# A change to a kernel

A Trainium2 kernel in Tile. Each change is traced through the code before it is run; then its result is given, and at the end why.

## The inputs

From the reference program:

~~~python
kernel_name = 'mk_decoder_preln_d4_seqx_r8_0f6668'
~~~

The reference program's inputs, by name, type and shape:

~~~text
x: float32 [64, 64, 128]
ctx_1024: float32 [64, 64, 128]
L0_attn_Wq: float32 [128, 128]
L0_attn_Wk: float32 [128, 128]
L0_attn_Wv: float32 [128, 128]
L0_attn_Wo: float32 [128, 128]
L0_attn_lq1: float32 [8]
L0_attn_lk1: float32 [8]
L0_attn_lq2: float32 [8]
L0_attn_lk2: float32 [8]
L0_attn_ln_g: float32 [16]
L0_attn_ln_b: float32 [16]
L0_ffn_q_node_w: float32 [15, 128]
L0_ffn_q_node_b: float32 [15]
L0_ffn_q_w1: float32 [16, 128, 64]
L0_ffn_q_b1: float32 [16, 64]
L0_ffn_q_w2: float32 [16, 64, 128]
L0_ffn_q_b2: float32 [16, 128]
L0_ffn_k_node_w: float32 [15, 128]
L0_ffn_k_node_b: float32 [15]
L0_ffn_k_w1: float32 [16, 128, 64]
L0_ffn_k_b1: float32 [16, 64]
L0_ffn_k_w2: float32 [16, 64, 128]
L0_ffn_k_b2: float32 [16, 128]
L0_ffn_v_node_w: float32 [15, 128]
L0_ffn_v_node_b: float32 [15]
L0_ffn_v_w1: float32 [16, 128, 64]
L0_ffn_v_b1: float32 [16, 64]
L0_ffn_v_w2: float32 [16, 64, 128]
L0_ffn_v_b2: float32 [16, 128]
L1_attn_Wqkv: float32 [128, 384]
L1_attn_bqkv: float32 [384]
L1_attn_Wout: float32 [128, 128]
L1_attn_bout: float32 [128]
L1_xattn_q_w: float32 [128, 128]
L1_xattn_k_w: float32 [128, 128]
L1_xattn_norm_w: float32 [128]
L1_xattn_gate_w: float32 [128, 128]
L1_xattn_gate_b: float32 [128]
L1_ffn_gate_w: float32 [128, 8]
L1_ffn_gate_b: float32 [8]
L1_ffn_sh_w1: float32 [128, 512]
L1_ffn_sh_b1: float32 [512]
L1_ffn_sh_w2: float32 [512, 128]
L1_ffn_sh_b2: float32 [128]
L1_ffn_ew1: float32 [8, 128, 512]
L1_ffn_eb1: float32 [8, 512]
L1_ffn_ew2: float32 [8, 512, 128]
L1_ffn_eb2: float32 [8, 128]
L2_attn_attention_mask: int32 [4, 512]
L2_attn_Wq: float32 [128, 128]
L2_attn_bq: float32 [128]
L2_attn_Wqa: float32 [128, 128]
L2_attn_bqa: float32 [128]
L2_attn_Wk: float32 [128, 128]
L2_attn_bk: float32 [128]
L2_attn_Wka: float32 [128, 128]
L2_attn_bka: float32 [128]
L2_attn_Wv: float32 [128, 128]
L2_attn_bv: float32 [128]
L2_attn_gamma: float32 [128]
L2_attn_beta: float32 [128]
L2_xattn_wq: float32 [128, 128]
L2_xattn_bq: float32 [128]
L2_xattn_wk: float32 [128, 128]
L2_xattn_bk: float32 [128]
L2_xattn_wv: float32 [128, 128]
L2_xattn_bv: float32 [128]
L2_xattn_wo: float32 [128, 128]
L2_xattn_bo: float32 [128]
L2_ffn_W1: float32 [512, 128]
L2_ffn_b1: float32 [512]
L2_ffn_W2: float32 [128, 512]
L2_ffn_b2: float32 [128]
L3_attn_Wq: float32 [128, 128]
L3_attn_bq: float32 [128]
L3_attn_Wk: float32 [128, 128]
L3_attn_bk: float32 [128]
L3_attn_Wv: float32 [128, 128]
L3_attn_bv: float32 [128]
L3_attn_Wo: float32 [128, 128]
L3_attn_bo: float32 [128]
L3_attn_gamma: float32 [128]
L3_attn_beta: float32 [128]
L3_attn_rel_bias: float32 [16, 32, 32]
L3_xattn_wq: float32 [4, 32, 32]
L3_xattn_wk: float32 [4, 32, 32]
L3_xattn_wv: float32 [4, 32, 32]
L3_xattn_bq: float32 [128]
L3_xattn_bk: float32 [128]
L3_xattn_bv: float32 [128]
L3_ffn_wr: float32 [8, 128]
L3_ffn_w1: float32 [8, 128, 512]
L3_ffn_b1: float32 [8, 512]
L3_ffn_w2: float32 [8, 512, 128]
L3_ffn_b2: float32 [8, 128]
~~~

## The kernel

This version passes the check below. Parts that the changes do not touch are left out, as marked.

~~~python
import math
from contextlib import ExitStack
import numpy as np
import ml_dtypes
import concourse.bass as bass
import concourse.tile as tile
from concourse import mybir
from concourse._compat import with_exitstack
F32 = mybir.dt.float32
BF16 = mybir.dt.bfloat16
I32 = mybir.dt.int32
AF = mybir.ActivationFunctionType
ALU = mybir.AluOpType
AX = mybir.AxisListType
PSUM = bass.MemoryType.PSUM
DRAM = bass.MemoryType.DRAM
P = 128
D = 128
S = 64
NSEQ = 64
NT = NSEQ * S // P
TB = 4
NB = NT // TB
BT = TB * P
NEG = -1.0e30
BIG = 1.0e30
OFF = -(2.0 ** 100)
CAP = 1280
NE = 8
LAYERS = (
    "L0_attn", "L0_xattn", "L0_ffn", "L1_attn", "L1_xattn", "L1_ffn",
    "L2_attn", "L2_xattn", "L2_ffn", "L3_attn", "L3_xattn", "L3_ffn",
)
class Pinned:
    def __init__(self, nc, tc):
        self.nc, self.tc, self.last = nc, tc, {}
        self.done = len(nc.cur_bb.bb.instructions)
    def __call__(self):
        new = list(self.nc.cur_bb.bb.instructions)[self.done :]
        self.done += len(new)
        for i in new:
            last = self.last.get(i.engine)
            if last is not None:
                self.tc.add_manual_dep(
                    i, last, mybir.DependencyInfo(mybir.DependencyClass.NoSync, mybir.DependencyReason.DATA),
                    reason="program order",
                )
            self.last[i.engine] = i.name
class Attention:
    def __init__(self, dec, wk, un, one, n, w, kv="x", ln2=None, bq=None, bk=None, bv=None, bo=None, wo=True,
                 diff=None, bias=None, restricted=False):
        self.d, self.nc, self.c = dec, dec.nc, dec.c
        self.wk, self.un, self.one, self.n, self.w = wk, un, one, n, w
        self.own, self.ln2, self.bq, self.bk, self.bv, self.bo = kv == "x", ln2, bq, bk, bv, bo
# ... lines 55 to 84 stand in the diff
        for i in range(2):
            v = one.tile([P, 8, 8, 2, dv + 1], F32, name=f"vx{i}", tag=f"vx{i}{n}")
            nc.gpsimd.memset(v, 1.0)
            vc = v.rearrange("p b h s e -> p (b h) s e")
            for s in range(2):
                nc.gpsimd.tensor_scalar(
                    vc[:, :, s, dv : dv + 1], vc[:, :, s, dv : dv + 1], c["ms"][:, s : s + 1], None, ALU.mult,
                )
            self.vx.append(v)
    def state(self, blk):
        return self.st.setdefault(blk, {})
    def stats(self, blk):
        xn = self.wk.tile([P, TB, D], F32, name="xn")
        self.d.layernorm(self.d.x[blk], xn, apply=self.nc.gpsimd)
        self.state(blk)["xn"] = xn
    def stats2(self, blk):
        xm = self.wk.tile([P, TB, D], F32, name="xm")
        self.d.layernorm(self.st[blk]["xn"], xm, apply=self.nc.gpsimd)
        self.st[blk]["xn"] = xm
    def turned(self, blk):
        st = self.st[blk]
        xT = st["xT"] = self.wk.tile([P, BT], F32, name="xT")
        tp = self.d.flat(self.d.transposed(st.pop("xn")))
        if self.ln2 is not None:
            self.nc.scalar.activation(xT, tp, AF.Identity, bias=self.ln2[1], scale=self.ln2[0])
# ... lines 110 to 167 stand in the diff
        qT, kx = st["qT"], st["kx"]
        sc = st["sc", u] = self.d.pair()
        for pr in range(2):
            for gi in range(2):
                g = 2 * gp + gi
                rows = slice(32 * g, 32 * g + 32)
                for b in range(2):
                    at = ((2 * dp + pr) * 2 + b) * S
                    nc.tensor.matmul(
# ... lines 177 to 194 stand in the diff
        em = None
        if self.restricted:
            nc.vector.tensor_scalar_max(mx, mx, 0.0)
            em = self.un.tile([P, 16], F32, name="em", bufs=4)
        ex = self.un.tile([P, 16, S], F32, name="ex")
        nc.vector.tensor_tensor(ex, sv, self.d.bc(mx.unsqueeze(2), [P, 16, S]), ALU.subtract)
        nc.scalar.activation(ex, ex, AF.Exp)
        if self.restricted:
            nc.scalar.activation(em, mx, AF.Exp, scale=-1.0)
        st["ex", u], st["em", u] = ex, em
    def turn(self, blk, u):
        st = self.st[blk]
        ex = st.pop(("ex", u))
        pT = st["pT", u] = self.un.tile([P, 2, TB, P], F32, name="pT")
        ev = ex.rearrange("p (g q h) k -> p g q (h k)", g=2, h=2)
        for gi in range(2):
            self.nc.scalar.copy(pT[:, gi], self.d.transposed(ev[:, gi]))
# ... lines 212 to 221 stand in the diff
                    for b in range(2):
                        nc.tensor.matmul(
                            av[b * S : (b + 1) * S, pr, 2 * gi + jp],
                            pT[:, gi, 2 * pr + jp, b * S : (b + 1) * S],
# ... lines 226 to 231 stand in the diff
            nc.vector.tensor_tensor(
                r.rearrange("p (r g j) -> p r g j", r=2, g=2),
                av16[:, :, dv].rearrange("p (r g j) -> p r g j", r=2, g=2),
                em.rearrange("p (g r j) -> p r g j", r=2, g=2), ALU.add,
            )
            nc.vector.reciprocal(r, r)
        else:
            nc.vector.reciprocal(r, av16[:, :, dv])
        if self.diff:
            r2 = r.rearrange("p (q s) -> p q s", s=2)
            nc.vector.tensor_scalar_mul(r2[:, :, 1], r2[:, :, 1], self.diff["neglam"])
            both = self.un.tile([P, 2, 4, 2, dv], F32, name="both", bufs=2)
            nc.vector.tensor_tensor(
                both.rearrange("p r q s e -> p (r q s) e"), av16[:, :, 0:dv],
                self.d.bc(r.unsqueeze(2), [P, 16, dv]), ALU.mult,
            )
            ov = o.rearrange("p t (h e) -> p t h e", e=16)
            nc.gpsimd.tensor_tensor(
                ov[:, 2 * dp : 2 * dp + 2, 4 * gp : 4 * gp + 4, :],
                both[:, :, :, 0, :], both[:, :, :, 1, :], ALU.add,
            )
        else:
            ov = o.rearrange("p t (h e) -> p t h e", e=8)
            nc.vector.tensor_tensor(
                ov[:, 2 * dp : 2 * dp + 2, 8 * gp : 8 * gp + 8, :],
                av.rearrange("p r q s e -> p r (q s) e")[:, :, :, 0:dv],
                self.d.bc(r.rearrange("p (r h) -> p r h", r=2).unsqueeze(3), [P, 2, 8, dv]), ALU.mult,
            )
    def center(self, blk):
        st = self.st[blk]
        st["oc"], st["sq"] = self.d.headnorm_center(self.wk, st["o"])
    def spread(self, blk):
        st = self.st[blk]
        st["o"] = self.d.headnorm_scale(st.pop("oc"), st.pop("sq"))
    def back(self, blk):
        nc, st = self.nc, self.st[blk]
        oT = st["oT"] = self.wk.tile([P, BT], F32, name="oT")
        tp = self.d.flat(self.d.transposed(st.pop("o")))
        if self.diff:
            nc.scalar.activation(oT, tp, AF.Identity, bias=self.diff["b"], scale=self.diff["g"])
        else:
            nc.scalar.copy(oT, tp)
        if self.bo is not None:
# ... lines 275 to 286 stand in the diff
class Decoder:
    def __init__(self, ctx, tc, ins, out):
        self.tc, self.nc, self.ins, self.out = tc, tc.nc, ins, out
        self.const = ctx.enter_context(tc.tile_pool(name="const", bufs=1))
        self.big = ctx.enter_context(tc.tile_pool(name="bigw", bufs=1))
        self.small = ctx.enter_context(tc.tile_pool(name="small", bufs=4))
        self.dram = ctx.enter_context(tc.tile_pool(name="scratch", bufs=1, space=DRAM))
        self.ps_mm = ctx.enter_context(tc.tile_pool(name="ps_mm", bufs=2, space=PSUM))
        self.ps_tp = ctx.enter_context(tc.tile_pool(name="ps_tp", bufs=2, space=PSUM))
        self.ps_av = ctx.enter_context(tc.tile_pool(name="ps_av", bufs=2, space=PSUM))
        self.flip = 0
        self.half = None
    def pool(self, ctx, name, bufs):
        return ctx.enter_context(self.tc.tile_pool(name=name, bufs=bufs, reuse_waits="tile"))
    def load(self, name, src, shape, dtype=F32, pool=None, tag=None):
        t = (pool or self.const).tile(list(shape), dtype, name=name, tag=tag or name)
        self.nc.sync.dma_start(t, src)
        return t
    def column(self, key):
        return self.load(f"{key}_c", self.ins[key].rearrange("(p o) -> p o", o=1), [P, 1])
    def row(self, key, n=D):
        return self.load(f"{key}_r", self.ins[key].partition_broadcast(P), [P, n])
    def pair(self):
        return self.ps_mm.tile([P, 2, BT], F32, name="mm", tag="mm")
    def mm(self, shape=(P, BT)):
        if self.half is None:
            t = self.half = self.pair()
            t = t[:, 0]
        else:
            t, self.half = self.half[:, 1], None
# ... lines 317 to 322 left out
    def acc(self, shape=(P, TB, D)):
        return self.ps_av.tile(list(shape), F32, name="av", tag="av")
    def evac(self, dst, src):
        self.flip ^= 1
        if self.flip:
            self.nc.scalar.copy(dst, src)
        else:
            self.nc.vector.tensor_copy(dst, src)
    def transposed(self, src, rows=P, cols=P):
        t = self.ps_tp.tile([P, TB, P], F32, name="tp", tag="tp")
        for i in range(TB):
            self.nc.tensor.transpose(t[:cols, i, :], src[:, i, :], self.ident)
# ... lines 335 to 337 left out
    def layernorm(self, src, dst, eps=1e-5, apply=None):
        nc, n = self.nc, src.shape[1]
        st = self.small.tile([P, n, 6], F32, name="ln_st", tag="ln_st")
        mv = self.small.tile([P, n, 2], F32, name="ln_mv", tag="ln_mv")
        rs = self.small.tile([P, n], F32, name="ln_rs", tag="ln_rs")
        for t in range(n):
            nc.vector.bn_stats(st[:, t, :], src[:, t, :])
# ... lines 345 to 347 left out
        for t in range(n):
            (apply or nc.vector).tensor_scalar(
                dst[:, t, :], src[:, t, :], mv[:, t, 0:1], rs[:, t : t + 1], ALU.subtract, ALU.mult
            )
    def rsqrt(self, dst, src, scale, eps):
        n = dst.shape[1]
        t = self.small.tile([P, n], F32, name="rs_t", tag=f"rs_t{n}")
        self.nc.gpsimd.tensor_scalar(t, src, scale, eps, ALU.mult, ALU.add)
        self.nc.gpsimd.tensor_tensor(dst, t, self.neghalf[:, :n], ALU.pow)
    def bc(self, ap, shape):
        return ap.to_broadcast(list(shape))
    def xblk(self, blk):
        return self.x[blk]
    def setup(self):
# ... lines 362 to 369 left out
        at = 0
# ... lines 371 to 374 left out
        self.c = c
        self.ident = c["ident"]
        self.neghalf = self.const.tile([P, P], F32, name="neghalf")
        nc.gpsimd.memset(self.neghalf, -0.5)
        self.ones = self.const.tile([P, P], F32, name="ones")
        nc.gpsimd.memset(self.ones, 1.0)
        self.onesb = self.const.tile([P, P], BF16, name="onesb")
        nc.gpsimd.memset(self.onesb, 1.0)
    def load_ctx(self, pool):
        self.ctxT = self.const.tile([P, NT * P], F32, name="ctxT")
        src = self.ins["ctx_1024"].rearrange("(n t p) d -> n p t d", t=TB, p=P)
        tiles = []
        for b in range(NB):
            t = pool.tile([P, TB, D], F32, name=f"ctx{b}")
            self.nc.sync.dma_start(t, src[b])
            self.evac(self.ctxT[:, b * BT : (b + 1) * BT], self.flat(self.transposed(t)))
            tiles.append(t)
        return tiles
    def load_mha(self, n):
        w = {}
        for k in MHA[n]["mats"]:
            w[k] = self.load(f"{n}_{k}", self.ins[f"{n}_{k}"], [P, P])
        return w
    def attend(self, *layers):
        with ExitStack() as ctx:
            pools = [self.pool(ctx, "at_wk", 2), self.pool(ctx, "at_un", 3), self.pool(ctx, "at_one", 1)]
            stream = [Attention(self, *pools, **kw) for kw in layers]
            at = {}
            def put(step, order, f, *args):
                at.setdefault(step, []).append((order, len(at.get(step, ())), f, args))
# ... lines 405 to 417 stand in the diff
                a.setup()
            pin = Pinned(self.nc, self.tc)
            for step in sorted(at):
                for _, _, f, args in sorted(at[step], key=lambda e: e[:2]):
                    f(*args)
                    pin()
    def headnorm_center(self, wk, o):
        nc, n = self.nc, TB * 8
        ov = o.rearrange("p t (h e) -> p (t h) e", e=16)
        mu = self.small.tile([P, n], F32, name="hn_mu")
        nc.vector.tensor_reduce(mu, ov, AX.X, ALU.add)
        nc.vector.tensor_scalar_mul(mu, mu, 1.0 / 16.0)
        oc = wk.tile([P, TB, D], F32, name="hn_oc")
        cv = oc.rearrange("p t (h e) -> p (t h) e", e=16)
        nc.gpsimd.tensor_tensor(cv, ov, self.bc(mu.unsqueeze(2), [P, n, 16]), ALU.subtract)
        sq = wk.tile([P, n, 16], F32, name="hn_sq", bufs=1)
        nc.gpsimd.tensor_tensor(sq, cv, cv, ALU.mult)
        return oc, sq
    def headnorm_scale(self, oc, sq):
        nc, n = self.nc, TB * 8
        cv = oc.rearrange("p t (h e) -> p (t h) e", e=16)
        vs = self.small.tile([P, n], F32, name="hn_vs")
        nc.vector.tensor_reduce(vs, sq, AX.X, ALU.add)
        rs = self.small.tile([P, n], F32, name="hn_rs")
        self.rsqrt(rs, vs, 1.0 / 16.0, 1e-5)
        nc.gpsimd.tensor_tensor(cv, cv, self.bc(rs.unsqueeze(2), [P, n, 16]), ALU.mult)
        return oc
    def L0_attn(self):
        nc, ins = self.nc, self.ins
        w = self.load_mha("L0_attn")
# ... lines 448 to 451 left out
        for i, k in enumerate(("ln_g", "ln_b")):
            src = ins[f"L0_attn_{k}"].rearrange("(e o) -> e o", o=1)
            for h in range(8):
                nc.sync.dma_start(gb[16 * h : 16 * h + 16, i : i + 1], src)
        pr = self.const.tile([P, 2, 8], F32, name="lam_p")
        nc.vector.tensor_tensor(pr, lq[:, 0:2], lq[:, 2:4], ALU.mult)
        lam = self.const.tile([P, 3], F32, name="lam")
        nc.vector.tensor_reduce(lam[:, 0:2], pr, AX.X, ALU.add)
# ... lines 460 to 462 left out
        self.attend(dict(n="L0_attn", w=w, diff={"neglam": lam[:, 2:3], "g": gb[:, 0:1], "b": gb[:, 1:2]}))
    def L1_attn(self):
        w = self.load_mha("L1_attn")
        return dict(n="L1_attn", w=w, bq=self.column("L1_attn_bq"), bk=self.column("L1_attn_bk"),
                 bv=self.row("L1_attn_bv"), bo=self.row("L1_attn_bo"))
    def L2_xattn(self):
        w = self.load_mha("L2_xattn")
        return dict(n="L2_xattn", w=w, kv="ctx", bq=self.column("L2_xattn_bq"), bk=self.column("L2_xattn_bk"),
                 bv=self.row("L2_xattn_bv"), bo=self.row("L2_xattn_bo"))
    def L3_attn(self):
# ... lines 473 to 475 left out
        with ExitStack() as ctx:
# ... lines 477 to 480 left out
            for half in range(2):
                ps = self.mm([32, 8, S])
                for h in range(8):
                    nc.tensor.matmul(ps[:, h, :], rb[:, 8 * half + h, :], c["mtb"][:32], start=True, stop=True)
                self.evac(u[:, 8 * half : 8 * half + 8, :], ps)
            for half in range(2):
                ps = self.mm([P, 2, 4, S])
                nc.tensor.matmul(
                    ps.rearrange("p a h k -> p (a h k)"), c["mta"][:32],
                    u[:, 8 * half : 8 * half + 8, :].rearrange("p h k -> p (h k)"), start=True, stop=True,
                )
                for a in range(2):
                    nc.vector.tensor_tensor(
                        rel[:, 2 * half + a, :].rearrange("p (h k) -> p h k", k=S), ps[:, a],
                        self.bc(c["causal"].unsqueeze(1), [P, 4, S]), ALU.add,
                    )
        return dict(n="L3_attn", w=w, ln2=(self.column("L3_attn_gamma"), self.column("L3_attn_beta")),
                 bq=self.column("L3_attn_bq"), bk=self.column("L3_attn_bk"),
                 bv=self.row("L3_attn_bv"), bo=self.row("L3_attn_bo"), bias=rel)
    def L3_xattn(self):
        nc = self.nc
        w = {}
        for k in ("Wq", "Wk", "Wv"):
# ... lines 504 to 509 left out
        return dict(n="L3_xattn", w=w, kv="ctx", bq=self.column("L3_xattn_bq"), bk=self.column("L3_xattn_bk"),
                 bv=self.row("L3_xattn_bv"), wo=False, restricted=True)
    def L0_xattn(self):
# ... lines 513 to 516 left out
        with ExitStack() as ctx:
            cn = self.load_ctx(self.pool(ctx, "dtw_cn", 1))
# ... lines 519 to 524 left out
            for blk in range(NB):
                ps = self.acc()
# ... lines 527 to 529 left out
    def distances(self, cn, ddt):
        nc = self.nc
        with ExitStack() as ctx:
            wk = self.pool(ctx, "dtw_wk", 2)
            for blk in range(NB):
# ... lines 535 to 541 left out
                tp = self.flat(self.transposed(xn))
                sT = wk.tile([P, BT], F32, name="sT")
                nc.scalar.mul(sT, tp, -2.0)
                qT = wk.tile([P, BT], F32, name="sqT")
                nc.scalar.activation(qT, tp, AF.Square)
                ps = self.mm([P, TB, S])
                for t in range(TB):
                    for b in range(2):
                        at = (2 * t + b) * S
                        o = ps[b * S : (b + 1) * S, t, :]
                        nc.tensor.matmul(o, self.ctxT[:, blk * BT + at : blk * BT + at + S], sT[:, at : at + S],
                                         start=True, stop=False)
                        nc.tensor.matmul(o, self.ones[:, :S], qT[:, at : at + S], start=False, stop=True)
                d2 = wk.tile([P, TB, S], F32, name="d2")
                nc.vector.tensor_tensor(d2, ps, self.bc(aa.unsqueeze(2), [P, TB, S]), ALU.add)
# ... lines 557 to 566 left out
    def path(self, dd, pd):
        nc = self.nc
        with ExitStack() as ctx:
            wk = self.pool(ctx, "dtw_wk2", 2)
            back = self.pool(ctx, "dtw_back", 1)
            du = back.tile([NSEQ, S, 2, S], BF16, name="du")
            lf = back.tile([NSEQ, S, S + 1], BF16, name="lf")
            with ExitStack() as cost:
# ... lines 575 to 604 left out
    def trace(self, one, wk, pd, du, lf):
        nc = self.nc
        pm = one.tile([NSEQ, S, S], F32, name="pm")
        st = one.tile([NSEQ, 2, S + 1], F32, name="st")
# ... lines 609 to 612 left out
        for i in range(S - 1, -1, -1):
            src = en
            if i < S - 1:
                nc.vector.tensor_tensor(
                    st[:, :, 0:S], self.bc(pm[:, i + 1 : i + 2, :], [NSEQ, 2, S]), du[:, i + 1], ALU.mult
                )
                src = wk.tile([NSEQ, S], F32, name="src")
                nc.vector.tensor_tensor(src, st[:, 0, 1 : S + 1], st[:, 1, 0:S], ALU.add)
            nc.vector.tensor_tensor_scan(
                pm[:, i, ::-1], lf[:, i, 1 : S + 1][:, ::-1], src[:, ::-1], 0.0, ALU.mult, ALU.add
            )
        nc.sync.dma_start(pd.rearrange("(b i) j -> b i j", i=S), pm)
    def softmax(self, wk, src, addend, tag):
        nc = self.nc
        s = wk.tile([P, TB, P], F32, name=f"{tag}_s")
        nc.vector.tensor_tensor(s, src, self.bc(addend.unsqueeze(1), [P, TB, P]), ALU.add)
# ... lines 629 to 631 left out
        nc.gpsimd.tensor_tensor(e, s, self.bc(mx.unsqueeze(2), [P, TB, P]), ALU.subtract)
        return self.softmax_end(e)
    def softmax_end(self, e, scale=1.0):
        nc = self.nc
        nc.scalar.activation(e, e, AF.Exp, scale=scale)
# ... lines 637 to 643 left out
        self.w1 = self.big.tile([P, 4608], F32, name="w1", tag="w1")
        self.w2 = self.big.tile([P, 4608], F32, name="w2", tag="w2")
        w1 = self.w1[:, 0:3072].rearrange("p (m l h) -> p m l h", m=3, h=64)
        w2 = self.w2[:, 0:3072].rearrange("p (m c o) -> p m c o", m=3, o=D)
# ... lines 648 to 650 left out
    def L0_ffn(self):
        nc, ins, c = self.nc, self.ins, self.c
        w1 = self.w1[:, 0:3072].rearrange("p (m c f) -> p m c f", m=3, f=P)
        w2 = self.w2[:, 0:3072].rearrange("p (m c o) -> p m c o", m=3, o=D)
        with ExitStack() as ctx:
# ... lines 656 to 660 left out
            em = self.load("f0_em", ins["c_leaf"], [96, 3, 8, P], BF16, pool=one)
# ... lines 662 to 670 left out
            for blk in range(NB):
# ... lines 672 to 674 left out
                xT = wk.tile([P, BT], F32, name="xT")
                self.evac(xT, self.flat(self.transposed(xn)))
                ps = self.mm([P, TB, 45])
                for t in range(TB):
                    nc.tensor.matmul(ps[:, t, :], xT[:, t * P : (t + 1) * P], nw, start=True, stop=True)
                cs = wk.tile([P, 2, TB, 45], F32, name="cs")
                nc.vector.tensor_tensor(cs[:, 1], ps, self.bc(nb.unsqueeze(1), [P, TB, 45]), ALU.add)
# ... lines 682 to 686 left out
                for lv in range(4):
# ... lines 688 to 692 left out
                    for s in range(2):
                        node = dec[s][:, :, n - 1 : 2 * n - 1]
                        if reach is None:
# ... lines 696 to 699 left out
                tp = self.flat(self.transposed(sel.rearrange("p t m l -> p t (m l)"), cols=96))
                selT = wk.tile([96, BT], F32, name="selT")
                nc.scalar.copy(selT, tp[:96])
                notT = wk.tile([96, BT], BF16, name="notT")
                nc.vector.tensor_scalar(notT, tp[:96], -1.0, 1.0, ALU.mult, ALU.add)
                qk, va = [], None
                for m in range(3):
                    hT = wk.tile([P, 8, BT], F32, name="hT")
                    for ch in range(8):
                        ps = self.mm()
                        nc.tensor.matmul(ps, w1[:, m, ch, :], xT, start=True, stop=False)
                        nc.tensor.matmul(ps, em[:, m, ch, :], notT, start=False, stop=True)
                        if ch % 2:
                            nc.vector.tensor_scalar(hT[:, ch], ps, b1[:, m, ch : ch + 1], 0.0, ALU.add, ALU.max)
                        else:
                            nc.scalar.activation(hT[:, ch], ps, AF.Relu, bias=b1[:, m, ch : ch + 1])
                    ps = self.acc([P, BT])
                    if m < 2:
# ... lines 718 to 720 left out
                        o = wk.tile([P, BT], F32, name=f"qk{m}")
                        if m:
                            nc.vector.tensor_copy(o, ps)
                        else:
                            nc.scalar.mul(o, ps, 128.0 ** -0.5)
# ... lines 726 to 739 left out
                pT = wk.tile([P, TB, P], F32, name="pT")
                self.evac(pT, self.transposed(e))
                ps = self.acc()
                for t in range(TB):
                    nc.tensor.matmul(ps[:, t, :], pT[:, t, :], va[:, t, :], start=True, stop=True)
# ... lines 745 to 748 left out
    def L1_xattn(self):
# ... lines 750 to 752 left out
        with ExitStack() as ctx:
# ... lines 754 to 760 left out
            for blk in range(NB):
# ... lines 762 to 769 left out
                ms = self.small.tile([P, TB], F32, name="ms")
                nc.vector.tensor_reduce(ms, sq, AX.X, ALU.add)
                rr = self.small.tile([P, TB], F32, name="rr")
                self.rsqrt(rr, ms, 1.0 / D, 1e-6)
                nc.gpsimd.tensor_tensor(sq, hid, self.bc(rr.unsqueeze(2), [P, TB, D]), ALU.mult)
                for h in range(2):
                    hs = slice(h * S, (h + 1) * S)
                    nc.vector.tensor_tensor(vp[hs, :, h, :], sq[hs], self.bc(nw[hs].unsqueeze(1), [S, TB, D]), ALU.mult)
                vT = wk.tile([P, TB, 2, P], F32, name="vT")
                vf = vp.rearrange("p t h d -> p (t h) d")
                for half in range(2):
                    self.evac(
                        vT.rearrange("p t h k -> p (t h) k")[:, 4 * half : 4 * half + 4, :],
                        self.transposed(vf[:, 4 * half : 4 * half + 4, :]),
# ... lines 784 to 787 left out
                qT = wk.tile([P, TB, 2, S], F32, name="qT")
                nc.scalar.mul(qT, ps, 128.0 ** -0.5)
                kT = wk.tile([P, TB, 2, P], F32, name="kT")
                for half in range(2):
                    ps = self.mm()
                    nc.tensor.matmul(
                        ps, kw, vT[:, 2 * half : 2 * half + 2].rearrange("p t h k -> p (t h k)"), start=True, stop=True
                    )
                    self.evac(kT[:, 2 * half : 2 * half + 2].rearrange("p t h k -> p (t h k)"), ps)
                ps = self.mm([P, TB, P])
                for t in range(TB):
                    for h in range(2):
                        nc.tensor.matmul(ps[h * S : (h + 1) * S, t, :], qT[:, t, h, :], kT[:, t, h, :], start=True, stop=True)
                e, ri = self.softmax(wk, ps, c["local"], "x1")
                pT = wk.tile([P, TB, P], F32, name="pT")
                self.evac(pT, self.transposed(e))
                ps = self.acc()
                for t in range(TB):
                    for h in range(2):
                        hs = slice(h * S, (h + 1) * S)
                        nc.tensor.matmul(ps[hs, t, :], pT[:, t, hs], vp[:, t, h, :], start=True, stop=True)
                ht = wk.tile([P, TB, D], F32, name="ht")
                nc.vector.tensor_tensor(ht, ps, self.bc(ri.unsqueeze(2), [P, TB, D]), ALU.mult)
                hT = wk.tile([P, BT], F32, name="hT")
                self.evac(hT, self.flat(self.transposed(hid)))
                ps = self.acc()
# ... lines 814 to 816 left out
                nc.vector.tensor_tensor(al, ps, self.bc(gb.unsqueeze(1), [P, TB, D]), ALU.add)
                nc.scalar.activation(al, al, AF.Exp, scale=-1.0)
# ... lines 819 to 824 left out
    def top2(self, pool, v):
        nc, c = self.nc, self.c
        shape = [P, NT, NE]
        prio = self.bc(c["prio"].unsqueeze(1), shape)
        got = []
        for k in range(2):
# ... lines 831 to 833 left out
            nc.vector.tensor_tensor(oh, v, self.bc(m.unsqueeze(2), shape), ALU.is_equal)
# ... lines 835 to 837 left out
            nc.vector.tensor_tensor(oh, oh, self.bc(f.unsqueeze(2), shape), ALU.is_equal)
# ... lines 839 to 846 left out
        self.w1 = self.big.tile([P, 4608], F32, name="w1", tag="w1")
        self.w2 = self.big.tile([P, 4608], F32, name="w2", tag="w2")
        w1 = self.w1.rearrange("p (e i) -> p e i", i=512)
        w2 = self.w2.rearrange("p (e c d) -> p e c d", e=9, d=D)
# ... lines 851 to 856 left out
    def L1_ffn(self):
        nc, ins = self.nc, self.ins
        w1 = self.w1.rearrange("p (e c f) -> p e c f", e=9, f=P)
        w2 = self.w2.rearrange("p (e c d) -> p e c d", e=9, d=D)
        with ExitStack() as ctx:
# ... lines 862 to 869 left out
            for blk in range(NB):
                xn = wk.tile([P, TB, D], F32, name="xn")
                self.layernorm(self.x[blk], xn)
                xT = one.tile([P, BT], F32, name=f"xT{blk}")
                self.evac(xT, self.flat(self.transposed(xn)))
                nc.gpsimd.tensor_tensor(self.x[blk], self.x[blk], xn, ALU.add)
                ps = self.mm([P, TB, NE])
                for t in range(TB):
                    nc.tensor.matmul(ps[:, t, :], xT[:, t * P : (t + 1) * P], gw, start=True, stop=True)
                nc.vector.tensor_tensor(
                    lg[:, blk * TB : (blk + 1) * TB, :], ps, self.bc(gb.unsqueeze(1), [P, TB, NE]), ALU.add
                )
                xTs.append(xT)
# ... lines 883 to 885 left out
            nc.vector.tensor_tensor(lg, lg, self.bc(mx.unsqueeze(2), shape), ALU.subtract)
# ... lines 887 to 889 left out
            nc.vector.tensor_tensor(lg, lg, self.bc(mx.unsqueeze(2), shape), ALU.mult)
# ... lines 891 to 896 left out
            nc.vector.tensor_tensor(oh1, oh1, self.bc(m1.unsqueeze(2), shape), ALU.mult)
            nc.vector.tensor_tensor(oh2, oh2, self.bc(m2.unsqueeze(2), shape), ALU.mult)
# ... lines 899 to 901 left out
            for blk in range(NB):
                x, xT = self.x[blk], xTs[blk]
# ... lines 904 to 906 left out
                for e in (8, 0, 1, 2, 3, 4, 5, 6, 7):
                    hT = wk.tile([P, 4, BT], F32, name="hT")
                    for ch in range(4):
                        ps = self.mm()
                        nc.tensor.matmul(ps, w1[:, e, ch, :], xT, start=True, stop=True)
                        nc.scalar.activation(hT[:, ch], ps, AF.Gelu_apprx_tanh, bias=b1[:, e, ch : ch + 1])
                    ps = self.acc()
# ... lines 914 to 928 left out
    def L2_attn(self):
# ... lines 930 to 932 left out
        with ExitStack() as ctx:
# ... lines 934 to 942 left out
            bqc = self.column(f"{n}_bq")
            ga, be = self.column(f"{n}_gamma"), self.column(f"{n}_beta")
            def pooled(srcT, val, wgt, bias, times, tag):
# ... lines 946 to 949 left out
                nc.vector.tensor_tensor(s, ps, self.bc(bias.unsqueeze(1), [P, TB, D]), ALU.add)
                mx = self.small.tile([P, TB], F32, name="sm_mx")
                nc.vector.tensor_reduce(mx, s, AX.X, ALU.max)
                nc.gpsimd.tensor_tensor(s, s, self.bc(mx.unsqueeze(2), [P, TB, D]), ALU.subtract)
# ... lines 954 to 963 left out
            for blk in range(NB):
# ... lines 965 to 969 left out
                hT = wk.tile([P, BT], F32, name="hT")
                nc.scalar.activation(hT, self.flat(self.transposed(xm)), AF.Identity, bias=be, scale=ga)
# ... lines 972 to 981 left out
                qT = wk.tile([P, BT], F32, name="qT")
                nc.scalar.activation(qT, ps, AF.Identity, bias=bqc)
                mk = pooled(qT, qkv[:, :, 0, :], wa[0], ba[0], qkv[:, :, 1, :], "pq")
                mT = wk.tile([P, BT], F32, name="mT")
# ... lines 986 to 988 left out
    def L2_ffn(self):
        nc, ins = self.nc, self.ins
        n = "L2_ffn"
        with ExitStack() as ctx:
# ... lines 993 to 1016 left out
            for blk in range(NB):
# ... lines 1018 to 1020 left out
                xT = wk.tile([P, BT], F32, name="xT")
                self.evac(xT, self.flat(self.transposed(xn)))
                nc.gpsimd.tensor_tensor(x, x, self.bc(b2.unsqueeze(1), [P, TB, D]), ALU.add)
                hT = wk.tile([P, 4, BT], F32, name="hT")
                for ch in range(4):
                    ps = self.mm()
                    nc.tensor.matmul(ps, tern[0][:, ch * P : (ch + 1) * P], xT, start=True, stop=True)
                    if ch % 2:
                        nc.vector.tensor_scalar(hT[:, ch], ps, b1[:, ch : ch + 1], 0.0, ALU.add, ALU.max)
                    else:
                        nc.scalar.activation(hT[:, ch], ps, AF.Relu, bias=b1[:, ch : ch + 1])
                ps = self.acc()
# ... lines 1033 to 1039 left out
        self.w1 = self.big.tile([P, 4608], F32, name="w1", tag="w1")
        self.w2 = self.big.tile([P, 4608], F32, name="w2", tag="w2")
        w1 = self.w1[:, 0:4096].rearrange("p (e i) -> p e i", i=512)
        w2 = self.w2[:, 0:4096].rearrange("p (e c d) -> p e c d", e=NE, d=D)
# ... lines 1044 to 1046 left out
    def setup_L3_ffn(self):
        self.xg = self.dram.tile([NE * CAP + 2 * NT * P, D], F32, name="moe_x")
        self.yg = self.dram.tile([NE * CAP, D], F32, name="moe_y")
        with ExitStack() as ctx:
# ... lines 1051 to 1056 left out
    def L3_ffn(self):
        nc, ins, c = self.nc, self.ins, self.c
        n = "L3_ffn"
        w1 = self.w1[:, 0:4096].rearrange("p (e c f) -> p e c f", e=NE, f=P)
        w2 = self.w2[:, 0:4096].rearrange("p (e c d) -> p e c d", e=NE, d=D)
        nr = CAP // P
        with ExitStack() as ctx:
# ... lines 1064 to 1070 left out
            for blk in range(NB):
                xn = one.tile([P, TB, D], F32, name=f"xn{blk}")
                self.layernorm(self.x[blk], xn)
                xT = wk.tile([P, BT], F32, name="xT")
                self.evac(xT, self.flat(self.transposed(xn)))
                ps = self.mm([P, TB, NE])
                for t in range(TB):
                    nc.tensor.matmul(ps[:, t, :], xT[:, t * P : (t + 1) * P], wr, start=True, stop=True)
# ... lines 1079 to 1091 left out
            before = one.tile([P, P], BF16, name="before")
            nc.vector.tensor_copy(before, c["before"])
            pre = self.mm([P, NT, NE])
            nc.tensor.matmul(pre.rearrange("p t e -> p (t e)"), before, mflat, start=True, stop=True)
# ... lines 1096 to 1110 left out
            slot = one.tile(shape, F32, name="slot")
            nc.vector.tensor_tensor(slot, pos, self.bc(c["ecap"].unsqueeze(1), shape), ALU.add)
            put, get = [], []
            tmp = one.tile(shape, F32, name="tmp")
            for k, oh in enumerate((oh1, oh2)):
# ... lines 1116 to 1124 left out
                gi = one.tile([P, NT], I32, name=f"gi{k}")
                nc.vector.tensor_copy(gi, pk)
                get.append(gi)
# ... lines 1128 to 1133 left out
                put.append(pi)
            for t in range(NT):
                for k in range(2):
                    nc.gpsimd.indirect_dma_start(
                        self.xg[:, :], bass.IndirectOffsetOnAxis(ap=put[k][:, t : t + 1], axis=0),
                        xns[t // TB][:, t % TB, :], None,
                    )
            for e in range(NE):
# ... lines 1142 to 1144 left out
                xT = wk.tile([P, CAP], F32, name="xgT")
                for r0 in range(0, nr, TB):
                    m = min(TB, nr - r0)
                    tp = self.ps_tp.tile([P, TB, P], F32, name="tp", tag="tp")
                    for i in range(m):
                        nc.tensor.transpose(tp[:, i, :], xe[:, r0 + i, :], self.ident)
                    self.evac(xT[:, r0 * P : (r0 + m) * P], self.flat(tp[:, 0:m, :]))
                ye = wk.tile([P, nr, D], F32, name="ye")
                for r0 in range(0, nr, TB):
                    m = min(TB, nr - r0)
                    hT = wk.tile([P, 4, BT], F32, name="hT")
                    for ch in range(4):
                        ps = self.mm()
                        nc.tensor.matmul(ps[:, : m * P], w1[:, e, ch, :], xT[:, r0 * P : (r0 + m) * P], start=True, stop=True)
                        nc.scalar.activation(
                            hT[:, ch, : m * P], ps[:, : m * P], AF.Gelu_apprx_tanh, bias=b1[:, e, ch : ch + 1]
                        )
                    ps = self.acc()
                    for i in range(m):
                        for ch in range(4):
                            nc.tensor.matmul(ps[:, i, :], hT[:, ch, i * P : (i + 1) * P], w2[:, e, ch, :],
                                             start=(ch == 0), stop=(ch == 3))
                    nc.vector.tensor_tensor(
                        ye[:, r0 : r0 + m, :], ps[:, 0:m, :], self.bc(b2[:, e : e + 1, :], [P, m, D]), ALU.add
                    )
                nc.sync.dma_start(self.yg[rows, :].rearrange("(c p) d -> p c d", p=P), ye)
            for t in range(NT):
                x = self.x[t // TB][:, t % TB, :]
                for k in range(2):
                    y = wk.tile([P, D], F32, name=f"y{k}", bufs=4)
                    nc.gpsimd.indirect_dma_start(
                        y, None, self.yg[:, :], bass.IndirectOffsetOnAxis(ap=get[k][:, t : t + 1], axis=0)
                    )
                    nc.vector.scalar_tensor_tensor(x, y, gate[k][:, t : t + 1], x, ALU.mult, ALU.add)
    def run(self, layers):
        nc = self.nc
        self.setup()
        if "L3_ffn" in layers:
            self.setup_L3_ffn()
# ... lines 1184 to 1190 stand in the diff
            if k == "L2_attn" and "L3_ffn" in layers:
                self.load_L3_ffn()
            if k == "L3_attn" and "L3_xattn" in layers:
                self.attend(self.L3_attn(), self.L3_xattn())
            elif k in ("L1_attn", "L2_xattn", "L3_attn", "L3_xattn"):
                if k != "L3_xattn" or "L3_attn" not in layers:
                    self.attend(getattr(self, k)())
            else:
                getattr(self, k)()
        out = self.out.rearrange("(n t p) d -> n p t d", t=TB, p=P)
        for b in range(NB):
            nc.sync.dma_start(out[b], self.x[b])
MHA = {
    "L0_attn": {"mats": ("Wq", "Wk", "Wv", "Wo")},
    "L1_attn": {"mats": ("Wq", "Wk", "Wv", "Wo")},
    "L2_xattn": {"mats": ("Wq", "Wk", "Wv", "Wo")},
    "L3_attn": {"mats": ("Wq", "Wk", "Wv", "Wo")},
}
CONST_COLS = (
    ("ident", P), ("same", P), ("local", P), ("cum", P), ("before", P), ("causal", S),
    ("mta", P), ("mtb", S), ("mj", 4), ("ms", 2), ("inv", 1), ("prio", NE), ("ecap", NE), ("spare", 2 * NT),
)
def constants():
    f = np.float32
    p = np.arange(P)
    half, q = p // S, p % S
    c = {"ident": np.eye(P)}
    c["same"] = np.where(half[:, None] == half[None, :], 0.0, NEG)
    k = np.arange(P)
    tok = np.where(half[:, None] == 0, k[None, :] < S, k[None, :] >= S)
    c["local"] = np.where(tok & (k[None, :] % S > q[:, None]), NEG, 0.0)
    c["cum"] = (half[:, None] == half[None, :]) & (q[:, None] <= q[None, :])
    c["before"] = p[:, None] < p[None, :]
# ... lines 1224 to 1236 left out
    c["mj"] = (p[:, None] // 8) % 4 == np.arange(4)[None, :]
    c["ms"] = half[:, None] == np.arange(2)[None, :]
# ... lines 1239 to 1248 left out
def layout(inputs):
    a = {k: np.asarray(v) for k, v in inputs.items()}
    o = {"x": a["x"].reshape(-1, D), "ctx_1024": a["ctx_1024"].reshape(-1, D)}
    for k in ("Wq", "Wk", "Wv", "Wo", "lq1", "lk1", "lq2", "lk2", "ln_g", "ln_b"):
# ... lines 1253 to 1279 left out
    for k in ("Wq", "bq", "Wqa", "bqa", "Wk", "bk", "Wka", "bka", "Wv", "bv", "gamma", "beta"):
# ... lines 1281 to 1295 left out
    for k in ("wq", "wk", "wv", "bq", "bk", "bv"):
# ... lines 1297 to 1305 left out
def decoder_kernel(ctx: ExitStack, tc: tile.TileContext, ins, out, layers=LAYERS):
# ... lines 1307 to 1324 left out
~~~

## The check

Each version is built for the chip and then run in the instruction-level simulator with its race detector on. The run must end, and the outputs must be finite and agree with the reference within bounds. A version can fail by a data race, a semaphore race, a deadlock, NaN or inf, wrong values, a read of memory that it has not written, or a refusal by the build. The simulator fills memory that was never written with NaN and refuses most reads of bytes that still belong to an earlier tile. Tile gives a tile its slot at its first write; tiles of one tag take their slots in the order in which the code first writes them, while other ready work may be reordered; a deadlock over slots is found when the kernel is built.

## Change 1, to the kernel above

~~~diff
--- before.py
+++ after.py
@@ -55,30 +55,41 @@
         self.diff, self.bias, self.restricted = diff, bias, restricted
         self.dv = 16 if diff else 8
         self.st = {}
-        self.before = [(-6, 50, self.stats), (-3, 15, self.turned), (-3, 60, self.queries), (-2, 60, self.vals)]
+        self.before = [
+            (-6, 70, self.stats), (-4, 15, self.turned), (-4, 80, self.project), (-3, 12, self.project_out),
+            (-2, 80, self.vals, 0), (-1, 12, self.vals_out, 0), (-1, 80, self.vals, 1), (0, 12, self.vals_out, 1),
+        ]
         if ln2 is not None:
-            self.before[0:1] = [(-7, 50, self.stats), (-5, 50, self.stats2)]
+            self.before[0:1] = [(-8, 70, self.stats), (-6, 70, self.stats2)]
         if wo:
-            self.after = [(5, 60, self.back), (6, 55, self.out)]
+            self.after = [(7, 15, self.back), (7, 80, self.out), (8, 32, self.residual)]
             if diff:
-                self.after = [(5, 60, self.center), (6, 60, self.spread), (7, 15, self.back), (7, 55, self.out)]
+                self.after = [(6, 75, self.center), (7, 75, self.spread)] + [
+                    (s + 2, o, f) for s, o, f in self.after
+                ]
         else:
-            self.after = [(5, 60, self.add)]
+            self.after = [(6, 75, self.add)]
     def setup(self):
         nc, c, one, n = self.nc, self.c, self.one, self.n
         qs = self.qs = 8.0 ** -0.5
-        self.bqs = self.bks = self.bvm = None
+        self.bqs = self.bvm = None
         if self.bq is not None:
             self.bqs = one.tile([P, 1], F32, name="bqs", tag=f"bqs{n}")
             nc.vector.tensor_scalar_mul(self.bqs, self.bq, qs)
-        if self.bk is not None:
-            self.bks = one.tile([P, 4], F32, name="bks", tag=f"bks{n}")
-            nc.vector.tensor_scalar_mul(self.bks, c["mj"], self.bk)
-        if self.bv is not None:
-            self.bvm = one.tile([P, 2, 8, 8, 8], F32, name="bvm", tag=f"bvm{n}")
+        if self.bv is not None and not self.restricted:
+            bvc = self.d.column(f"{n}_bv")
+            ps = self.d.acc([P, D])
+            rep = one.tile([P, P], F32, name="bvrep", tag=f"bvrep{n}")
+            nc.gpsimd.tensor_copy(rep, self.d.bc(bvc, [P, P]))
+            nc.tensor.matmul(ps, rep, self.w["Wo"], start=True, stop=True)
+            bo = one.tile([P, D], F32, name="bo2", tag=f"bo2{n}")
+            nc.vector.tensor_tensor(bo, ps, self.bo, ALU.add)
+            self.bo = bo
+        elif self.bv is not None:
+            self.bvm = one.tile([P, 2, 4, 8, 8], F32, name="bvm", tag=f"bvm{n}")
             bvv = self.bv.rearrange("p (h s d) -> p s h d", s=2, d=8)
             for s in range(2):
-                for b in range(8):
+                for b in range(4):
                     nc.gpsimd.tensor_scalar(self.bvm[:, s, b], bvv[:, s], c["ms"][:, s : s + 1], None, ALU.mult)
         self.vx = []
         dv = self.dv
@@ -110,58 +121,62 @@
         else:
             self.nc.scalar.copy(xT, tp)
         st["kvT"] = xT if self.own else self.d.ctxT[:, blk * BT : (blk + 1) * BT]
-    def queries(self, blk):
+    def project(self, blk):
+        nc, st = self.nc, self.st[blk]
+        for k, src in (("Wq", st["xT"]), ("Wk", st["kvT"])):
+            ps = st[k] = self.d.acc([P, BT])
+            nc.tensor.matmul(ps, self.w[k], src, start=True, stop=True)
+    def project_out(self, blk):
         nc, st = self.nc, self.st[blk]
         qT = st["qT"] = self.wk.tile([P, BT], F32, name="qT")
-        ps = self.d.acc([P, BT])
-        nc.tensor.matmul(ps, self.w["Wq"], st["xT"], start=True, stop=True)
+        ps = st.pop("Wq")
         if self.bqs is None:
             nc.scalar.mul(qT, ps, self.qs)
         else:
             nc.scalar.activation(qT, ps, AF.Identity, bias=self.bqs, scale=self.qs)
+        kT = self.wk.tile([P, BT], F32, name="kT")
+        ps = st.pop("Wk")
+        if self.bk is None:
+            nc.scalar.copy(kT, ps)
+        else:
+            nc.scalar.activation(kT, ps, AF.Identity, bias=self.bk)
         kx = st["kx"] = self.wk.tile([P, 4, BT], F32, name="kx")
-        ps = self.d.acc([P, BT])
-        nc.tensor.matmul(ps, self.w["Wk"], st["kvT"], start=True, stop=True)
         for j in range(4):
             m = self.c["mj"][:, j : j + 1]
-            bk = None if self.bks is None else self.bks[:, j : j + 1]
-            if j == 3:
-                if bk is None:
-                    nc.vector.tensor_scalar_mul(kx[:, j], ps, m)
-                else:
-                    nc.vector.tensor_scalar(kx[:, j], ps, m, bk, ALU.mult, ALU.add)
-            elif bk is None:
-                nc.scalar.mul(kx[:, j], ps, m)
+            if j % 2 or self.diff:
+                nc.vector.tensor_scalar_mul(kx[:, j], kT, m)
             else:
-                nc.scalar.activation(kx[:, j], ps, AF.Identity, bias=bk, scale=m)
-    def vals(self, blk):
+                nc.gpsimd.tensor_scalar(kx[:, j], kT, m, None, ALU.mult)
+    def vals(self, blk, half):
+        st = self.st[blk]
+        kvT = st["kvT"]
+        ps = st["ps_v", half] = self.d.acc([P, 4, D])
+        for b in range(4):
+            for s in range(2):
+                self.nc.tensor.matmul(
+                    ps[s * S : (s + 1) * S, b, :], kvT[:, (4 * half + b) * S : (4 * half + b + 1) * S],
+                    self.w["Wv"], start=True, stop=True,
+                )
+    def vals_out(self, blk, half):
         nc, dv, st = self.nc, self.dv, self.st[blk]
         v = st["v"] = self.vx[blk % 2]
-        kvT = st["kvT"]
-        for half in range(2):
-            ps = self.d.acc([P, 4, D])
-            for b in range(4):
-                for s in range(2):
-                    nc.tensor.matmul(
-                        ps[s * S : (s + 1) * S, b, :], kvT[:, (4 * half + b) * S : (4 * half + b + 1) * S],
-                        self.w["Wv"], start=True, stop=True,
-                    )
-            vo = v[:, 4 * half : 4 * half + 4].rearrange("p b h s e -> p (b h) s e")
-            for s in range(2):
-                m = self.c["ms"][:, s : s + 1]
-                if self.diff:
-                    src = ps.rearrange("p b (h d) -> p (b h) d", d=16)
-                else:
-                    src = ps.rearrange("p b (h s d) -> p (b h) s d", s=2, d=8)[:, :, s, :]
-                if self.bvm is not None:
-                    nc.vector.scalar_tensor_tensor(
-                        vo[:, :, s, 0:dv], src, m,
-                        self.bvm[:, s, 0:4].rearrange("p b h d -> p (b h) d"), ALU.mult, ALU.add,
-                    )
-                elif s:
-                    nc.vector.tensor_scalar_mul(vo[:, :, s, 0:dv], src, m)
-                else:
-                    nc.scalar.mul(vo[:, :, s, 0:dv], src, m)
+        ps = st.pop(("ps_v", half))
+        vo = v[:, 4 * half : 4 * half + 4].rearrange("p b h s e -> p (b h) s e")
+        for s in range(2):
+            m = self.c["ms"][:, s : s + 1]
+            if self.diff:
+                src = ps.rearrange("p b (h d) -> p (b h) d", d=16)
+            else:
+                src = ps.rearrange("p b (h s d) -> p (b h) s d", s=2, d=8)[:, :, s, :]
+            if self.bvm is not None:
+                nc.vector.scalar_tensor_tensor(
+                    vo[:, :, s, 0:dv], src, m,
+                    self.bvm[:, s].rearrange("p b h d -> p (b h) d"), ALU.mult, ALU.add,
+                )
+            elif half:
+                nc.vector.tensor_scalar_mul(vo[:, :, s, 0:dv], src, m)
+            else:
+                nc.scalar.mul(vo[:, :, s, 0:dv], src, m)
     def scores(self, blk, u):
         nc, st = self.nc, self.st[blk]
         dp, gp = divmod(u, 2)
@@ -177,18 +192,21 @@
                         sc[b * S : (b + 1) * S, gi, pr * 256 : (pr + 1) * 256],
                         qT[rows, at : at + S],
                         kx[rows, :, at : at + S],
-                        start=self.bias is None or pr == 0, stop=self.bias is None,
+                        start=self.bias is None or gi == 1 or pr == 0, stop=self.bias is None or gi == 1,
                     )
         if self.bias is not None:
-            for gi in range(2):
-                nc.tensor.matmul(
-                    sc[:, gi].rearrange("p (r k) -> p r k", r=2), self.d.ident,
-                    self.d.bc(self.bias[:, 2 * gp + gi : 2 * gp + gi + 1, :], [P, 2, 256]),
-                    start=False, stop=True,
-                )
+            nc.tensor.matmul(
+                sc[:, 0].rearrange("p (r k) -> p r k", r=2), self.d.ident,
+                self.d.bc(self.bias[:, 2 * gp : 2 * gp + 1, :], [P, 2, 256]),
+                start=False, stop=True,
+            )
     def soft(self, blk, u):
         nc, st = self.nc, self.st[blk]
         sc = st.pop(("sc", u))
+        if self.bias is not None:
+            g = 2 * (u % 2) + 1
+            hb = sc[:, 1].rearrange("p (r k) -> p r k", r=2)
+            nc.vector.tensor_tensor(hb, hb, self.d.bc(self.bias[:, g : g + 1, :], [P, 2, 256]), ALU.add)
         mx = self.un.tile([P, 16], F32, name="mx", bufs=4)
         sv = sc.rearrange("p g (r k) -> p (g r) k", k=S)
         nc.vector.tensor_reduce(mx, sv, AX.X, ALU.max)
@@ -212,10 +230,8 @@
     def values(self, blk, u):
         nc, st, dv = self.nc, self.st[blk], self.dv
         dp, gp = divmod(u, 2)
-        if u == 0:
-            st["o"] = self.wk.tile([P, TB, D], F32, name="o")
-        o, v, pT, em = st["o"], st["v"], st.pop(("pT", u)), st.pop(("em", u))
-        av = self.d.acc([P, 2, 4, 2, dv + 1])
+        v, pT = st["v"], st.pop(("pT", u))
+        av = st["av", u] = self.d.acc([P, 2, 4, 2, dv + 1])
         for gi in range(2):
             for pr in range(2):
                 for jp in range(2):
@@ -226,6 +242,12 @@
                             v[:, (2 * dp + pr) * 2 + b, 2 * (2 * gp + gi) + jp],
                             start=True, stop=True,
                         )
+    def norm(self, blk, u):
+        nc, st, dv = self.nc, self.st[blk], self.dv
+        dp, gp = divmod(u, 2)
+        if u == 0:
+            st["o"] = self.wk.tile([P, TB, D], F32, name="o")
+        o, av, em = st["o"], st.pop(("av", u)), st.pop(("em", u))
         r = self.un.tile([P, 16], F32, name="r", bufs=4)
         av16 = av.rearrange("p r q s e -> p (r q s) e")
         if self.restricted:
@@ -275,12 +297,14 @@
             x = self.d.x[blk]
             nc.gpsimd.tensor_tensor(x, x, self.d.bc(self.bo.unsqueeze(1), [P, TB, D]), ALU.add)
     def out(self, blk):
-        nc, x = self.nc, self.d.x[blk]
-        oT = self.st.pop(blk)["oT"]
-        ps = self.d.acc()
+        st = self.st[blk]
+        oT = st.pop("oT")
+        ps = st["ps_o"] = self.d.acc()
         for t in range(TB):
-            nc.tensor.matmul(ps[:, t, :], oT[:, t * P : (t + 1) * P], self.w["Wo"], start=True, stop=True)
-        nc.vector.tensor_tensor(x, x, ps, ALU.add)
+            self.nc.tensor.matmul(ps[:, t, :], oT[:, t * P : (t + 1) * P], self.w["Wo"], start=True, stop=True)
+    def residual(self, blk):
+        x = self.d.x[blk]
+        self.nc.vector.tensor_tensor(x, x, self.st.pop(blk)["ps_o"], ALU.add)
     def add(self, blk):
         x, o = self.d.x[blk], self.st.pop(blk)["o"]
         self.nc.gpsimd.tensor_tensor(x, x, o, ALU.add)
@@ -405,13 +429,14 @@
             for l, a in enumerate(stream):
                 for blk in range(NB):
                     first = (l * NB + blk) * 4
-                    for step, order, f in a.before:
-                        put(first + step, order, f, blk)
+                    for step, order, f, *args in a.before:
+                        put(first + step, order, f, blk, *args)
                     for u in range(4):
                         put(first + u - 1, 20, a.scores, blk, u)
                         put(first + u, 30, a.soft, blk, u)
                         put(first + u + 1, 10, a.turn, blk, u)
                         put(first + u + 2, 40, a.values, blk, u)
+                        put(first + u + 3, 31, a.norm, blk, u)
                     for step, order, f in a.after:
                         put(first + step, order, f, blk)
             for a in stream:
@@ -1184,7 +1209,8 @@
         if "L0_ffn" in layers:
             self.load_L0_ffn()
         if "L0_xattn" not in layers:
-            self.load_ctx(self.pool(ExitStack(), "ctx_t", 1))
+            with ExitStack() as ctx:
+                self.load_ctx(self.pool(ctx, "ctx_t", 1))
         for k in layers:
             if k == "L1_attn" and "L1_ffn" in layers:
                 self.load_L1_ffn()
~~~

### Trace

1. Hunks in order.
- `__init__`: new step tables; `queries` splits into `project`/`project_out`, `vals` into `vals`/`vals_out` per half, `out` into `out`/`residual`.
- `setup`: `bks` removed; `bv` folded into `bo2` by a matmul into a `ps_av` tile (tag "av"); `bvm` shrinks to 4 rows.
- `project`..`vals_out`: "av" tiles are held across steps; new SBUF tile `kT`; masks on vector and gpsimd.
- `scores`/`soft`: bias for `gi == 1` is added by vector in place in PSUM (`ps_mm`); start/stop flags change.
- `values`/`norm`: the `av` tile is read one step later; `o` moves to `norm`.
- `out`/`residual`: `ps_o` is held one step.
- `attend`: extra args, `norm` at step `first+u+3`, order 31.
- `run`: the `load_ctx` pool gets a `with`, only when "L0_xattn" is absent; it is in `LAYERS`.

2. Slots of tag "av". `ps_av` has `bufs=2` and `acc` always uses `tag="av"`. `Pinned` chains each engine's instructions in program order. Can a third "av" tile be first written while two live tiles still have readers queued behind it?

Events relative to `first` = F, as (step, order):
- `Wq`, `Wk`: written (F-4, 80), read by scalar at (F-3, 12).
- `ps_v` 0: written (F-2, 80), read (F-1, 12).
- `ps_v` 1: written (F-1, 80), read (F, 12).
- `av` u: written (F+u+2, 40), read by vector in `norm` at (F+u+3, 31).
- `ps_o`, plain: written (F+7, 80), read (F+8, 32). With `diff`: written (F+9, 80), read (F+10, 32).

3. First trips of `L0_attn` (`diff`; F = 0, 4, 8, ...).
- Step -4: `Wq0`, `Wk0` take both slots; read at -3.
- Steps -2, -1: `ps_v` 0 and 1 of block 0, one live at a time.
- Step 0: `vals_out(0,1)` frees at 12; `project(1)` writes `Wq1`, `Wk1` at 80. Two live, both read at (1, 12).
- Step 2: `av(0,0)` at 40, `ps_v(1,0)` at 80. Two live.
- Step 3: `vals_out(1,0)` at 12 and `norm(0,0)` at 31 free both; `av(0,1)` at 40, `ps_v(1,1)` at 80. Two live.
So far the count stays at 2.

4. Step 4, by order. `turn` (10), `vals_out(1,1)` (12) frees `ps_v(1,1)`, `turned(2)` (15), `scores` (20), `soft` (30), `norm(0,1)` (31) frees `av(0,1)`. `values(0,2)` (40) writes `av(0,2)`: one live. `project(2)` (80) writes `Wq2`: two live. It then writes `Wk2`, the third tile. `Wk2` needs a release of `Wq2` or of `av(0,2)`.

5. Can `Wq2` be released before `Wk2` is written? Its only reader is `nc.scalar.mul(qT, ps, self.qs)` in `project_out(2)` at (5, 12). On scalar it is pinned behind (5, 10), which is `turn(1,0)` (F = 4, u = 0, step 4+0+1). `turn` runs `self.nc.scalar.copy(pT[:, gi], self.d.transposed(ev[:, gi]))`. That copy reads PE transposes traced at step 5, pinned on PE behind the `Wk2` matmul of step 4. So `Wk2` precedes the transposes, the copy and the `qT` read, and this release cannot come first.

6. Can `av(0,2)` be released first? Its readers are in `norm(0,2)` at (5, 31) on vector: `reciprocal(r, av16[:, :, dv])` and the multiply into `both`. Vector work pinned ahead of it in step 5:
- (5, 12) `nc.vector.tensor_scalar_mul(kx[:, j], kT, m)`; with `self.diff` all four j go to vector. `kT` comes from `nc.scalar.copy(kT, ps)` with `ps = st.pop("Wk")`, the tile that has no slot.
- (5, 30) `soft(1,1)` reads `sc` written at (4, 20), which is no obstacle by itself.

The first item closes a cycle: the `Wk2` matmul waits for the slot, the slot waits for `norm(0,2)`, `norm` sits behind the `kx` multiply, which waits for `kT`, which waits for the `Wk2` matmul. Both releases depend on `Wk2`. This is a deadlock over slots, fixed by the pinned order and independent of timing.

7. Does it depend on `diff`? In plain layers odd j still go to vector (`if j % 2`), so the same cycle stands at step F+4. From step 8 on, `ps_o` makes it worse: for `diff`, `out(0)` at (9, 80) and `av(1,3)` at (9, 40) fill both slots again. The old `queries` read each "av" tile within the same call, right after its write, so no such cycle existed.

8. PSUM and SBUF space, met at build as well. PSUM pools are unchanged: `ps_mm` 2 × 2 banks, `ps_tp` 2, `ps_av` 2, total 8. `acc([P, D])` is 512 B and fits a bank. SBUF gains `kT` 2 × 2048 B and `bvrep`, `bo2` 512 B each per layer; `bvm` drops from 4096 B to 2048 B. The total cannot be formed, since the allocations are partly left out.

9. Operand legality. `nc.gpsimd.tensor_scalar(kx[:, j], kT, m, ...)` reads `kT` in SBUF, and `rep` is copied from `bvc` in SBUF; the Trainium skill, page "PSUM — Partial Sum Buffer", bars GpSimd from PSUM, and neither touches it. In `soft`, `tensor_tensor(hb, hb, bias)` has one PSUM input, an fp32 PSUM write, and `rel` in SBUF, which meets that page's one-input and 4-byte rules.

10. Flags in `scores` with bias. `sc[:, 0]` and `sc[:, 1]` are separate banks (512 fp32 each). Bank 0: `start` at `pr == 0` for b = 0 and b = 1, on partitions 0-63 and 64-127; `pr == 1` finds clear bits and overwrites; the identity matmul then adds. Bank 1: every matmul starts and stops, on disjoint columns or quadrants, and nothing accumulates. The vector add uses g = 2·(u % 2)+1 = 2·gp+1, the old index for `gi = 1`.

11. The folded bias. `rep[k, m] = bv[k]`, so `rep.T @ Wo` gives `bv @ Wo` on every row; softmax rows sum to 1 when not `restricted`, so the fold is exact. Every layer with `bv` and without `restricted` has `bo` and `Wo`. `column(f"{n}_bv")` reads a key that `row` already uses. `kx = (ps + bk)·m` equals the old `ps·m + mj·bk`.

12. Moved reads. `vx[blk % 2]`: `vals_out(2,0)` writes at (7, 12), after the last `values(0,3)` at (5, 40). `st["v"]` is set at F-1, before `values` at F+2. `em` lives from F+u to F+u+3 at order 31, four at once, and `bufs=4` holds them. `back` at F+7 follows the last `norm` at F+6.

13. Weighing. The values, flags and operands close. The fault of steps 4 to 6 is certain: at step 4 of `L0_attn`, the first layer, `Wk2` is a third live "av" tile in a pool of two, and both releases lie behind it in the pinned order. A space refusal is possible but unsupported by the printed lines. The forecast is a deadlock over slots, found when the kernel is built.

Verdict before the run: it deadlocks (chance of passing: 3 in 100).

### Result

The version deadlocked.

~~~text
DeadlockException: Deadlock detected!
Tile w1_5532 (needed by I-5534, InstDMACopy from kernel.py::877) is waiting for a slot of tag 'w1' (without tag= or offset=, a tile's tag is its name) of pool 'bigw' (bufs=1); all of that tag's slots are held by w1_115.
Tile w2_5533 (needed by I-5535, InstDMACopy from kernel.py::878) is waiting for a slot of tag 'w2' (without tag= or offset=, a tile's tag is its name) of pool 'bigw' (bufs=1); all of that tag's slots are held by w2_116.
Tile av_522 (needed by I-523, InstMatmult from kernel.py::128) is waiting for a slot of tag 'av' (without tag= or offset=, a tile's tag is its name) of pool 'ps_av' (bufs=2); all of that tag's slots are held by av_503, av_520.
If the tiles on a line above must be live at the same time, raise bufs= for their tag or give some of them another tag.
  line 1348, in kernel: nc = program(arrays)
  line 1342, in program: with tile.TileContext(nc) as tc:
~~~

## Trying a fix

Steps 4 to 6 found it: `av_522` is `Wk2`, blocked at I-523; `av_520` is `Wq2`, `av_503` is `av(0,2)`. The w1/w2 lines are later loads. Plain layers repeat it at F+7: `av`, `ps_o`, then `ps_v`. Projections need the idle `ps_mm` pair; `out` needs another step.

~~~diff
--- before.py
+++ after.py
@@ -63,8 +63,8 @@
             self.before[0:1] = [(-8, 70, self.stats), (-6, 70, self.stats2)]
         if wo:
-            self.after = [(7, 15, self.back), (7, 80, self.out), (8, 32, self.residual)]
+            self.after = [(7, 15, self.back), (8, 80, self.out), (9, 32, self.residual)]
             if diff:
                 self.after = [(6, 75, self.center), (7, 75, self.spread)] + [
-                    (s + 2, o, f) for s, o, f in self.after
+                    (s + 1, o, f) for s, o, f in self.after
                 ]
         else:
@@ -124,6 +124,7 @@
     def project(self, blk):
         nc, st = self.nc, self.st[blk]
-        for k, src in (("Wq", st["xT"]), ("Wk", st["kvT"])):
-            ps = st[k] = self.d.acc([P, BT])
+        pair = self.d.pair()
+        for i, (k, src) in enumerate((("Wq", st["xT"]), ("Wk", st["kvT"]))):
+            ps = st[k] = pair[:, i]
             nc.tensor.matmul(ps, self.w[k], src, start=True, stop=True)
     def project_out(self, blk):
~~~

After (s, 30) only one score pair is live; the projection pair fills the second slot at 80 and is read at 12, before scores at 20. Tag "av" then holds at most two: one `av` plus `ps_o` at F+8 (plain) or F+9 (`diff`), or plus one `ps_v` on the other steps. `back` with `diff` at F+8 follows `spread` at F+7. PSUM stays at eight banks. The SBUF total, with `kT` added, remains the main risk. Chance of passing: 86 in 100.

The patched version passed the check.

The run confirms that the patched tables order and build, that SBUF space holds with `kT`, and that the values agree; the patched version was not run on a chip. The patch cures the fault. `Wq` and `Wk` still run a step ahead, now on a `ps_mm` slot. Plain layers give up one step on `out` and `residual`, while `diff` runs `back` one step sooner. No run tested the pair and the shifted steps separately.

## Why change 1 failed

The rule comes from the code and the message: a tag with `bufs=2` can hold a third tile only if a release does not wait for that tile's own write, and `Pinned` fixes what each engine does first.

Before the change, each "av" tile's readers were traced in the same call as its writes, so no reader stood behind a later tile's write.

On a chip. The build stops while the instructions are being ordered, so no program exists and nothing reaches a chip.

The trace in hindsight. The right cause was reached: step 4 counted the third tile, and steps 5 and 6 closed both releases.

Step 7 is false in "From step 8 on, `ps_o` makes it worse". With `diff`, `ps_o` is first written at step 9, where two tiles are live, within `bufs=2`. The real second overflow is in layers with `wo` and without `diff`, at F+7: `av(blk+1,1)`, `ps_o` and `ps_v(blk+2,1)`, in that order. Both releases are on vector behind `vals_out` at F+8, which reads the third tile. This follows from the tables; no run showed it alone. In the patched version `ps_o` is written at F+8 in these layers, and the projections no longer use the tag.

Step 8 left SBUF space open on left-out lines. The patched version keeps `kT`, `bvrep` and `bo2` and builds, which settles it. Two of its figures do not hold for every layer: `bvrep` and `bo2` exist only in layers with `bv` and without `restricted`, where `bvm` disappears altogether, and `bvm` drops to 2048 B only in the `restricted` layer. It also leaves the flags and the folded bias of steps 10 and 11 alone, and passes in the simulator.

To carry over. When a change moves the readers of a tile to a later step under pinned program order, count the live tiles of that tag at every step, for each layer variant, against `bufs`. Where the count is exceeded, check whether every release waits, by engine order or through the data, for the write that is waiting for the slot.
